# Layer norm, multi-head attention and routed expert feed-forward with final norm

A Trainium2 kernel in raw Bass, and a series of changes to it. Each change is traced through the code, then its result is given.

The kernel runs five hand-written instruction streams that are ordered only by semaphores. It normalises x, transposes it and splits it into high and low parts, then runs 32 attention units (4 batches by 8 head pairs) in which the tensor engine forms scores, the scalar engine exponentiates, the vector engine finds maxima and inverses, and the pool engine sums probabilities and accumulates output shares. The router is worked in between the units and eight experts follow, with a second normalisation at the end. The eight PSUM banks are shared by hand: 0 to 3 for scores, 4 and 5 for maxima, 6 and 7 for projections, outputs and denominators, with `turned`, `turn_bank` and `rows_bank` borrowing banks 4, 5 and 3. Most per-unit SBUF tiles have two slots chosen by `u % 2`.

## The inputs

The reference program's inputs, by name, type and shape:

~~~text
L0_attn_h: float32 [4, 512, 128]
L0_attn_Wq: float32 [128, 1024]
L0_attn_Wk: float32 [128, 1024]
L0_attn_Wv: float32 [128, 1024]
L0_attn_Wo: float32 [1024, 128]
L0_attn_gamma: float32 [128]
L0_attn_beta: float32 [128]
L0_ffn_router_w: float32 [8, 128]
L0_ffn_gate_w: float32 [8, 128, 256]
L0_ffn_gate_b: float32 [8, 256]
L0_ffn_up_w: float32 [8, 128, 256]
L0_ffn_up_b: float32 [8, 256]
L0_ffn_down_w: float32 [8, 256, 128]
L0_ffn_down_b: float32 [8, 128]
~~~

## The kernel

This version passes the check below. Parts that the changes do not touch are left out, as marked.

~~~python
from contextlib import ExitStack
import concourse.bass as bass
from concourse import mybir
ALU = mybir.AluOpType
ACT = mybir.ActivationFunctionType
AX = mybir.AxisListType
F32 = mybir.dt.float32
F32R = mybir.dt.float32r
P = 128
B, S, D = 4, 512, 128
T = B * S
NT = T // P
TB = S // P
DH = 64
NP = 8
E = 8
F = 256
NF = F // P
EPS = 1e-5
SCALE = DH ** -0.5
def layer_kernel(nc: bass.Bass, x, wq, wk, wv, wo, gamma, beta, router_w,
                 gate_w, gate_b, up_w, up_b, down_w, down_b, out):
    xr = x.rearrange("b (t p) d -> p (b t) d", p=P)
    outr = out.rearrange("b (t p) d -> p (b t) d", p=P)
    with ExitStack() as ctx:
        def sb(name, shape, dt=F32):
            return ctx.enter_context(nc.sbuf_tensor(name, shape, dt))
        def sem(name):
            return ctx.enter_context(nc.semaphore(name))
        ident = sb("ident", [P, P])
        ones = sb("ones", [P, P])
        ones_r = sb("ones_r", [P, P], F32R)
        pick = sb("pick", [P, TB])
        rest = sb("rest", [P, NT, D])
        xn = sb("xn", [P, NT, D])
        xt_hi = sb("xt_hi", [P, T], F32R)
        xt_lo = sb("xt_lo", [P, T], F32R)
        gb = sb("gb", [P, 2, D])
        prob = sb("prob", [P, NT, E])
        above = sb("above", [P, NT, E, E])[:, :, :, :]
        rank = sb("rank", [P, NT, E])[:, :, :]
        biast = sb("biast", [P, 2, E * NF])
        bias_now = sb("bias_now", [P, 2, 2, NF])
        down_bias = sb("down_bias", [E, D])
        small = sb("small", [P, 8, NT])
        stats = sb("stats", [P, NT, 6])
        mv = sb("mv", [P, NT, 2])
        stats2 = sb("stats2", [P, NT, 6])
        mv2 = sb("mv2", [P, NT, 2])
        rows = sb("rows", [P, 2, D])
        grow = sb("grow", [1, 2, D])
        rw_hi = sb("rw_hi", [P, E], F32R)
        rw_lo = sb("rw_lo", [P, E], F32R)
        wqk_hi = sb("wqk_hi", [P, 2, NP * P], F32R)
        wqk_lo = sb("wqk_lo", [P, 2, NP * P], F32R)
        wv_hi = sb("wv_hi", [P, NP * P], F32R)
        wv_lo = sb("wv_lo", [P, NP * P], F32R)
        wo_sb = sb("wo_sb", [P, NP, D])
        v_now = sb("v_now", [P, TB, NP * P])
        k_hi = sb("k_hi", [P, 2, S], F32R)
        k_lo = sb("k_lo", [P, 2, S], F32R)
        q_hi = sb("q_hi", [P, 2, S], F32R)
        q_lo = sb("q_lo", [P, 2, S], F32R)
        shift = sb("shift", [P, 2, S], F32R)
        q_top = sb("q_top", [P, 2, P])
        probs = sb("probs", [P, 2, TB, 2, S])
        psums = sb("psums", [P, 3, 2, S])
        o_norm = sb("o_norm", [P, S])
        inv_den = sb("inv_den", [P, S])
        guess = sb("guess", [P, S])
        o_raw = sb("o_raw", [P, 2, S])
        share = sb("share", [P, S])
        w_in = [sb(f"w_in{i}", [P, 2, F])[:, :, :] for i in range(2)]
        w_hi = [sb(f"w_hi{i}", [P, 2, F], F32R)[:, :, :] for i in range(2)]
        w_lo = [sb(f"w_lo{i}", [P, 2, F], F32R)[:, :, :] for i in range(2)]
        wd = [sb(f"wd{i}", [P, NF, D])[:, :, :] for i in range(2)]
        hid = [sb(f"hid{i}", [P, NF, S])[:, :, :] for i in range(2)]
        gated = [sb(f"gated{c}", [P, S])[:, :] for c in range(NF)]
        probt = sb("probt", [E, S])[:, :]
        raw = probs[:, 1, :, :, :].rearrange("p k h s -> p (k h s)")
        wqk = raw[:, 0:2 * NP * P].rearrange("p (a n) -> p a n", a=2)
        wv_in = raw[:, 2 * NP * P:3 * NP * P]
        bias_rows, router_rows = rows[0:2 * E * NF, 0, :], rows[0:E, 1, :]
        psum = ctx.enter_context(nc.psum_tensor("psum", [P, 8, 512], F32))
        sc_bank, mx_bank = 0, 4
        v_bank = k_bank = 6
        q_bank = 7
        o_psum = psum[:, 6, :]
        den_psum = psum[:, 7, :]
        turned = psum[:, mx_bank, 0:P]
        turn_bank = 5
        rows_bank = 3
        gate_bank, down_bank, probt_bank = 0, 4, 6
        x_loaded = [sem(f"x_loaded{b}") for b in range(B)]
        wv_loaded = sem("wv_loaded")
        rows_loaded = sem("rows_loaded")
        wqk_loaded = sem("wqk_loaded")
        wo_loaded = sem("wo_loaded")
        const_made = sem("const_made")
        pick_made = sem("pick_made")
        wv_rounded = sem("wv_rounded")
        wv_split = sem("wv_split")
        wqk_rounded = sem("wqk_rounded")
        w_split = sem("w_split")
        w_split_all = sem("w_split_all")
        stat_step = sem("stat_step")
# ... lines 107 to 162 left out
        UNITS = NP * B
        LAST = UNITS - 1
        def slice_of(u):
            if u == 0:
                return None
            b, j = (u - 1) // NP, (u - 1) % NP
            if j < TB:
                return (TB * b + j, 1) if b else None
            return (TB * (b + 1) + j - TB, 0) if b + 1 < B else None
        def slices_before(u):
            return 2 * TB + sum(slice_of(i) is not None for i in range(u))
        def v_needed(u):
            b, pair = u // NP, u % NP
            return NP * b + (2 * TB if pair >= TB or b == 0 else TB)
        def share_bank(u):
            return 7 if u < LAST - 1 else 6
        block = ctx.enter_context(nc.Block())
        @block.tensor
        def _(pe):
            def turn(b, bank):
                for k in range(TB):
                    pe.wait_ge(xn_ready, TB * b + k + 1)
                    mm = pe.transpose(psum[:, bank, P * k:P * k + P], xn[:, TB * b + k, :], ident[:, :])
                mm.then_inc(xt_turned, 1)
            def turn_rows():
                pe.wait_ge(rows_loaded, 96)
                n = 2 * E * NF
                pe.transpose(psum[:, rows_bank, 0:n], bias_rows, ident[0:n, 0:n])
                pe.transpose(psum[:, rows_bank, 64:64 + E], router_rows, ident[0:E, 0:E])
                for a in range(2):
                    mm = pe.matmul(psum[:, rows_bank, 128 + D * a:128 + D * a + D], ones[0:1, :], grow[:, a, :],
                                   start=True, stop=True)
                mm.then_inc(rows_turned, 1)
            def project_v(t, half, bank):
                cols, tok = slice(512 * half, 512 * half + 512), slice(P * t, P * t + P)
                o = psum[:, bank, :]
                pe.matmul(o, xt_hi[:, tok], wv_hi[:, cols], start=True, stop=False)
                pe.matmul(o, xt_hi[:, tok], wv_lo[:, cols], start=False, stop=False)
                pe.matmul(o, xt_lo[:, tok], wv_hi[:, cols], start=False, stop=True).then_inc(v_ready, 1)
            def route_logits(b, bank):
                pe.wait_ge(xt_lo_ready, b + 1)
                for t in range(TB * b, TB * b + TB):
                    at = E * (t % TB)
                    o, tok = psum[:, bank, at:at + E], slice(P * t, P * t + P)
                    pe.matmul(o, xt_hi[:, tok], rw_hi[:, :], start=True, stop=False)
                    pe.matmul(o, xt_hi[:, tok], rw_lo[:, :], start=False, stop=False)
                    mm = pe.matmul(o, xt_lo[:, tok], rw_hi[:, :], start=False, stop=True)
                mm.then_inc(logits_ready, 1)
            def project(u):
                b, pair = u // NP, u % NP
                tok, cols = slice(S * b, S * b + S), slice(P * pair, P * pair + P)
                if pair == 0:
                    pe.wait_ge(xt_lo_ready, b + 1)
                if u == 0:
                    pe.wait_ge(w_split, 2)
                if u == 2:
                    pe.wait_ge(w_split_all, 1)
                for which, bank in ((1, k_bank), (0, q_bank)):
                    o = psum[:, bank, :]
                    if u >= 3:
                        pe.wait_ge(*((o_copied, u - 2) if which else (inv_ready, 2 * u - 5)))
                    elif u >= 1:
                        pe.wait_ge(lo_ready, 2 * u - which)
                    pe.matmul(o, wqk_hi[:, which, cols], xt_hi[:, tok], start=True, stop=False)
                    pe.matmul(o, wqk_lo[:, which, cols], xt_hi[:, tok], start=False, stop=False)
                    pe.matmul(o, wqk_hi[:, which, cols], xt_lo[:, tok], start=False, stop=True).then_inc(qk_ready, 1)
            def scores_for_max(u, qt):
                par = u % 2
                if qt == 0:
                    pe.wait_ge(hi_ready, 2 * u + 2)
                else:
                    pe.wait_ge(top_ready, 4 * u + qt)
                for h in range(2):
                    of = slice(DH * h, DH * h + DH)
                    mm = pe.matmul(psum[:, mx_bank + h, :], q_hi[of, par, P * qt:P * qt + P], k_hi[of, par, :],
                                   start=True, stop=True)
                mm.then_inc(top_scores, 1)
            def turn_max(u):
                pe.wait_ge(top_ready, 4 * u + 4)
                pe.transpose(turned, q_top[:, u % 2, :], ident[:, :]).then_inc(top_turned, 1)
            def scores(u, kt):
                par, keys = u % 2, slice(P * kt, P * kt + P)
                for n, (of_k, of_q) in enumerate(((k_hi, q_hi), (k_lo, q_hi), (k_hi, q_lo))):
                    for h in range(2):
                        of = slice(DH * h, DH * h + DH)
                        pe.matmul(psum[:, sc_bank + 2 * (kt % 2) + h, :], of_k[of, par, keys], of_q[of, par, :],
                                  start=(n == 0), stop=False)
            def scores_shift(u, kt):
                for h in range(2):
                    of = slice(DH * h, DH * h + DH)
                    mm = pe.matmul(psum[:, sc_bank + 2 * (kt % 2) + h, :], ones_r[of, :], shift[of, u % 2, :],
                                   start=False, stop=True)
                mm.then_inc(scores_ready, 1)
            def values(u, kt):
                pair, par = u % NP, u % 2
                for h in range(2):
                    at = P * pair + DH * h
                    mm = pe.matmul(o_psum[DH * h:DH * h + DH, :], v_now[:, kt, at:at + DH],
                                   probs[:, par, kt, h, :], start=(kt == 0), stop=(kt == TB - 1))
                if kt == TB - 1:
                    mm.then_inc(pv_done, 1)
            def denominators(u):
                pe.wait_ge(sums_ready, u + 1)
                if u >= 1:
                    pe.wait_ge(inv_ready, 2 * u)
                for h in range(2):
                    mm = pe.matmul(den_psum[DH * h:DH * h + DH, :], ones[:, 0:DH], psums[:, u % 2, h, :],
                                   start=True, stop=True)
                mm.then_inc(den_ready, 1)
            def last_denominators():
                pe.wait_ge(part_sums, 2 * LAST + 1)
                pe.wait_ge(inv_ready, 2 * LAST)
                for h in range(2):
                    parts = (psums[:, LAST % 2, h, :], probs[:, LAST % 2, 2, h, :], probs[:, LAST % 2, 3, h, :])
                    for i, part in enumerate(parts):
                        mm = pe.matmul(den_psum[DH * h:DH * h + DH, :], ones[:, 0:DH], part,
                                       start=(i == 0), stop=(i == len(parts) - 1))
                mm.then_inc(den_ready, 1)
            def output_share(u):
                pe.wait_ge(o_ready, u + 1)
                bank = share_bank(u)
                for t in range(TB):
                    mm = pe.matmul(psum[:, bank, P * t:P * t + P], o_norm[:, P * t:P * t + P],
                                   wo_sb[:, u % NP, :], start=True, stop=True)
                mm.then_inc(wo_ready, 1)
            def unit(u):
                more = u + 1 < UNITS
                pe.wait_ge(lo_ready, 2 * u + 2)
                pe.wait_ge(*((probs_ready, 4 * u - 1) if u else (v_kept, 2 * TB)))
                scores(u, 0)
                if u:
                    pe.wait_ge(probs_ready, 4 * u)
                scores(u, 1)
                pe.wait_ge(shift_ready, u + 1)
                scores_shift(u, 0)
                scores_shift(u, 1)
                if 3 <= u <= 5:
                    pe.wait_ge(xt_lo_ready, u - 1)
                if u == 0 or 6 <= u <= 8:
                    pe.wait_ge(logits_kept, u - 4 if u else 1)
                if more:
                    scores_for_max(u + 1, 0)
                    pe.wait_ge(lo_ready, 2 * u + 3)
                if slice_of(u):
                    project_v(*slice_of(u), v_bank)
                if more:
                    pe.wait_ge(lo_ready, 2 * u + 4)
                if u >= 2:
                    output_share(u - 2)
                if more:
                    scores_for_max(u + 1, 1)
                if u >= 1:
                    pe.wait_ge(v_kept, max(slices_before(u + 1), v_needed(u - 1)))
                    for kt in range(TB):
                        values(u - 1, kt)
                    if u >= 2:
                        pe.wait_ge(share_copied, u - 1)
                    denominators(u - 1)
                if more:
                    scores_for_max(u + 1, 2)
                pe.wait_ge(probs_ready, 4 * u + 1)
                scores(u, 2)
                scores_shift(u, 2)
                pe.wait_ge(probs_ready, 4 * u + 2)
                scores(u, 3)
                scores_shift(u, 3)
                if more:
                    scores_for_max(u + 1, 3)
                if u + 2 < UNITS:
                    project(u + 2)
                if more:
                    turn_max(u + 1)
                if 2 <= u <= 4:
                    turn(u - 1, turn_bank)
                if 5 <= u <= 7:
                    route_logits(u - 4, turn_bank)
            def turn_prob(b):
                if b:
                    pe.wait_ge(probt_kept, b)
                for k in range(TB):
                    mm = pe.transpose(psum[0:E, probt_bank, P * k:P * k + P], prob[:, TB * b + k, :], ident[:, :])
                mm.then_inc(probt_turned, 1)
            def routed_bias(b):
                pe.wait_ge(probt_kept, b + 1)
                if b:
                    pe.wait_ge(bias_kept, b)
                for k in range(TB):
                    mm = pe.matmul(psum[:, probt_bank + 1, P * k:P * k + P], probt[:, P * k:P * k + P],
                                   down_bias[:, :], start=True, stop=True)
                mm.then_inc(bias_ready, 1)
# ... lines 353 to 363 left out
            def down(e, par, blk, first):
                n = 4 * e + blk
                pe.wait_ge(hid_ready, 2 * n + 2)
                if not (first and blk < 2):
                    pe.wait_ge(y_added, 4 * n - 4)
                for t in range(TB):
                    for c in range(NF):
                        mm = pe.matmul(psum[:, down_bank + blk % 2, P * t:P * t + P],
                                       hid[blk % 2][:, c, P * t:P * t + P], wd[par][:, c, :],
                                       start=(c == 0), stop=(c == NF - 1))
                mm.then_inc(down_ready, 1)
            def expert(e, par, first):
                pe.wait_ge(w_parted, 2 * e + 2)
                for blk in range(B):
                    for c in range(NF):
                        gate_up(e, par, blk, c, first)
                    if blk:
                        down(e, par, blk - 1, first)
                    elif not first:
                        down(e - 1, 1 - par, B - 1, False)
            pe.wait_ge(const_made, 3)
            turn_rows()
            turn(0, turn_bank)
            project(0)
            for t in range(TB):
                scores_for_max(0, t)
                if t == 0:
                    pe.wait_ge(wv_split, 2)
                for half in range(2):
                    n = 2 * t + half
                    if n == rows_bank:
                        pe.wait_ge(rows_kept, 4)
                    if n >= 4:
                        pe.wait_ge(v_kept, n - 3)
                    project_v(t, half, n % 4)
            turn_max(0)
            project(1)
            route_logits(0, turn_bank)
            for u in range(UNITS):
                unit(u)
            pe.wait_ge(o_copied, LAST)
            pe.wait_ge(probs_ready, 4 * LAST + 4)
            for kt in range(TB):
                values(LAST, kt)
            last_denominators()
            pe.wait_ge(o_copied, LAST + 1)
            output_share(LAST - 1)
            pe.wait_ge(w_parted, 2)
# ... lines 412 to 414 left out
            gate_up(0, 0, 1, 1, True)
            pe.wait_ge(share_copied, LAST)
            output_share(LAST)
            down(0, 0, 0, True)
# ... lines 419 to 423 left out
            pe.wait_ge(prob_ready, 1)
            pe.wait_ge(share_copied, LAST + 1)
            pe.wait_ge(inv_ready, 2 * LAST + 2)
            for blk in range(B):
                for c in range(NF):
                    gate_up(1, 1, blk, c, False)
                turn_prob(blk)
                down(*((1, 1, blk - 1) if blk else (0, 0, B - 1)), False)
                routed_bias(blk)
            with pe.Fori(1, E // 2) as twice:
                for par in range(2):
                    expert(2 * twice + par, par, False)
            down(E - 1, 1, B - 1, False)
        @block.scalar
        def _(act):
            def inverse_root(g, n):
                act.wait_ge(var_ready, n)
                act.activation(small[:, 1, g], small[:, 0, g], ACT.Ln).then_inc(var_log, 1)
                act.wait_ge(var_log, 1 if n == 1 else 2)
                act.activation(small[:, 2, g], small[:, 1, g], ACT.Exp, scale=-0.5).then_inc(root_ready, 1)
            def round_wv(half):
                cols = slice(512 * half, 512 * half + 512)
                act.activation(wv_hi[:, cols], wv_in[:, cols], ACT.Copy).then_inc(wv_rounded, 1)
            def copy_xt(b, bank):
                act.wait_ge(xt_turned, b + 1)
                act.activation(xt_hi[:, S * b:S * b + S], psum[:, bank, :], ACT.Copy).then_inc(xt_hi_ready, 1)
            def keep_v(n, t, half, bank):
                act.wait_ge(v_ready, n + 1)
                act.activation(v_now[:, t % TB, 512 * half:512 * half + 512], psum[:, bank, :], ACT.Copy)\
                   .then_inc(v_kept, 1)
            def keep_logits(b, bank):
                act.wait_ge(logits_ready, b + 1)
                act.activation(prob[:, TB * b:TB * b + TB, :].rearrange("p t e -> p (t e)"),
                               psum[:, bank, 0:TB * E], ACT.Copy).then_inc(logits_kept, 1)
            def upper(u):
                par = u % 2
                act.wait_ge(qk_ready, 2 * u + 1)
                act.activation(k_hi[:, par, :], psum[:, k_bank, :], ACT.Copy).then_inc(hi_ready, 1)
                act.wait_ge(qk_ready, 2 * u + 2)
                act.activation(q_hi[:, par, :], psum[:, q_bank, :], ACT.Copy).then_inc(hi_ready, 1)
            def copy_output(u):
                act.wait_ge(pv_done, u + 1)
                act.activation(o_raw[:, u % 2, :], o_psum, ACT.Copy).then_inc(o_copied, 1)
            def guess_inverse(u):
                act.wait_ge(den_ready, u + 1)
                act.activation(guess[:, :], den_psum, ACT.Ln).then_inc(log_ready, 1)
                act.wait_ge(log_ready, u + 1)
                act.activation(guess[:, :], guess[:, :], ACT.Exp, scale=-1.0).then_inc(guess_ready, 1)
            def copy_share(u):
                act.wait_ge(wo_ready, u + 1)
                if u >= 1:
                    act.wait_ge(added, u)
                act.activation(share[:, :], psum[:, share_bank(u), :], ACT.Copy).then_inc(share_copied, 1)
            def exponent(u, kt):
                act.wait_ge(scores_ready, 4 * u + kt + 1)
                bank = sc_bank + 2 * (kt % 2)
                act.activation(probs[:, u % 2, kt, :, :], psum[:, bank:bank + 2, :], ACT.Exp, scale=SCALE)\
                   .then_inc(probs_ready, 1)
            def unit(u):
                if u >= 2:
                    act.wait_ge(sums_ready, u - 1)
                if u == LAST:
                    act.wait_ge(shifted, 1)
                    act.activation(prob[:, :, :], prob[:, :, :], ACT.Exp).then_inc(exp_ready, 1)
                if u == 1:
                    act.wait_ge(w_split_all, 1)
                exponent(u, 0)
                if slice_of(u):
                    keep_v(slices_before(u), *slice_of(u), v_bank)
                exponent(u, 1)
                if u >= 2:
                    copy_share(u - 2)
                if u >= 1:
                    copy_output(u - 1)
                    guess_inverse(u - 1)
                exponent(u, 2)
                exponent(u, 3)
                if u + 2 < UNITS:
                    upper(u + 2)
                if 2 <= u <= 4:
                    copy_xt(u - 1, turn_bank)
                if 5 <= u <= 7:
                    keep_logits(u - 4, turn_bank)
                if u == 1:
                    inverse_root(slice(TB, NT), 4)
            def gate(e, par, blk, c):
                step = 8 * e + 2 * blk + c
                act.wait_ge(gate_ready, step + 1)
                if not (isinstance(e, int) and e == 0 and blk == 0):
                    act.wait_ge(hid_ready, step - 1)
                act.activation(gated[c], psum[:, gate_bank + 2 * c, :], ACT.Silu,
                               bias=bias_now[:, par, 0, c:c + 1]).then_inc(silu_ready, 1)
            def expert(e, par):
                act.wait_ge(bias_set, e + 1)
                for blk in range(B):
                    for c in range(NF):
                        gate(e, par, blk, c)
            act.dma_start(wv_in, wv).then_inc(wv_loaded, 16)
            act.preload_act_table_set("natural_log_exp_and_others")
            inverse_root(slice(0, TB), 1)
            act.wait_ge(wv_loaded, 16)
            round_wv(0)
            round_wv(1)
            copy_xt(0, turn_bank)
            upper(0)
            act.wait_ge(wqk_loaded, 32)
            act.activation(wqk_hi[:, :, 2 * P:], wqk[:, :, 2 * P:], ACT.Copy).then_inc(wqk_rounded, 1)
            for n in range(2 * TB):
                keep_v(n, n // 2, n % 2, n % 4)
            upper(1)
            keep_logits(0, turn_bank)
            for u in range(UNITS):
                unit(u)
            copy_output(LAST)
            guess_inverse(LAST)
            copy_share(LAST - 1)
            act.wait_ge(bias_set, 1)
            for blk in range(B):
                for c in range(NF):
                    gate(0, 0, blk, c)
                if blk == 1:
                    copy_share(LAST)
            act.wait_ge(bias_set, 2)
            for blk in range(B):
# ... lines 548 to 550 left out
                if blk:
                    act.wait_ge(bias_ready, blk)
                act.activation(probt, psum[0:E, probt_bank, :], ACT.Copy).then_inc(probt_kept, 1)
                if blk == 2:
                    act.wait_ge(base_var, 1)
# ... lines 556 to 560 left out
        def _(dve):
# ... lines 562 to 575 left out
            def roots(g, n):
                nonlocal step
                dve.wait_ge(root_ready, n)
                for out, a, b in ((3, 2, 2), (3, 3, 0), (3, None, None), (2, 2, 3)):
                    if a is None:
                        dve.tensor_scalar(small[:, 3, g], small[:, 3, g], -0.5, 1.5, ALU.mult, ALU.add)\
                           .then_inc(stat_step, 1)
                    else:
                        dve.tensor_tensor(small[:, out, g], small[:, a, g], small[:, b, g], ALU.mult)\
                           .then_inc(stat_step, 1)
                    step += 1
                    dve.wait_ge(stat_step, step)
            def norm(b):
                for t in range(TB * b, TB * b + TB):
                    dve.scalar_tensor_tensor(out=xn[:, t, :], in0=rest[:, t, :], scalar=mv[:, t, 0:1],
                                             in1=small[:, 2, t:t + 1].to_broadcast([P, D]),
                                             op0=ALU.subtract, op1=ALU.mult).then_inc(xn_ready, 1)
            def lower_xt(b, bank):
                dve.wait_ge(xt_hi_ready, b + 1)
                dve.tensor_tensor(xt_lo[:, S * b:S * b + S], psum[:, bank, :],
                                  xt_hi[:, S * b:S * b + S].bitcast(F32), ALU.subtract).then_inc(xt_lo_ready, 1)
            def keep_rows():
                dve.wait_ge(rows_turned, 1)
                dve.tensor_copy(biast[:, :, :].rearrange("p a n -> p (a n)"), psum[:, rows_bank, 0:2 * E * NF])\
                   .then_inc(rows_kept, 1)
                dve.tensor_copy(rw_hi[:, :], psum[:, rows_bank, 64:64 + E]).then_inc(rows_kept, 1)
                dve.tensor_copy(gb[:, :, :].rearrange("p a n -> p (a n)"), psum[:, rows_bank, 128:128 + 2 * D])\
                   .then_inc(rows_kept, 1)
                dve.wait_ge(rows_kept, 3)
                dve.tensor_tensor(rw_lo[:, :], psum[:, rows_bank, 64:64 + E], rw_hi[:, :].bitcast(F32), ALU.subtract)\
                   .then_inc(rows_kept, 1)
            def route_shift():
                dve.wait_ge(logits_kept, B)
                dve.tensor_reduce(small[:, 4, :], prob[:, :, :], AX.X, ALU.max).then_inc(route_step, 1)
                dve.wait_ge(route_step, 1)
                top = small[:, 4, :].unsqueeze(2).to_broadcast([P, NT, E])
                dve.tensor_tensor(prob[:, :, :], prob[:, :, :], top, ALU.subtract).then_inc(shifted, 1)
            inv = small[:, 6, :].unsqueeze(2).to_broadcast([P, NT, E])
            def route_softmax():
                dve.wait_ge(exp_ready, 1)
                dve.tensor_reduce(small[:, 5, :], prob[:, :, :], AX.X, ALU.add).then_inc(route_step, 1)
                dve.wait_ge(route_step, 2)
                dve.reciprocal(small[:, 6, :], small[:, 5, :]).then_inc(route_step, 1)
                dve.wait_ge(route_step, 3)
                dve.tensor_tensor(prob[:, :, :], prob[:, :, :], inv, ALU.mult).then_inc(route_step, 1)
            def route_compare():
                dve.wait_ge(route_step, 4)
                for k in range(E):
                    for lo, hi, op in ((0, k + 1, ALU.is_gt), (k + 1, E, ALU.is_ge)):
                        if hi > lo:
                            other = prob[:, :, k:k + 1].to_broadcast([P, NT, hi - lo])
                            dve.tensor_tensor(above[:, :, lo:hi, k], other, prob[:, :, lo:hi], op)\
                               .then_inc(route_step, 1)
            compared = 4 + 2 * E - 1
            def route_rank():
                dve.wait_ge(route_step, compared)
                dve.tensor_reduce(rank, above, AX.X, ALU.add).then_inc(route_step, 1)
# ... lines 633 to 644 left out
            def add_routed_bias(b):
                dve.wait_ge(bias_ready, b + 1)
                dve.wait_ge(y_added, TB * b + TB)
                part = rest[:, TB * b:TB * b + TB, :].rearrange("p t d -> p (t d)")
                dve.tensor_tensor(part, psum[:, probt_bank + 1, :], part, ALU.add).then_inc(bias_kept, 1)
            def lower(u):
                par = u % 2
                dve.wait_ge(hi_ready, 2 * u + 1)
                dve.tensor_tensor(k_lo[:, par, :], psum[:, k_bank, :], k_hi[:, par, :].bitcast(F32), ALU.subtract)\
                   .then_inc(lo_ready, 1)
                dve.wait_ge(hi_ready, 2 * u + 2)
                dve.tensor_tensor(q_lo[:, par, :], psum[:, q_bank, :], q_hi[:, par, :].bitcast(F32), ALU.subtract)\
                   .then_inc(lo_ready, 1)
            def maximum(u, qt):
                dve.wait_ge(top_scores, 4 * u + qt + 1)
                tops = q_top[:, u % 2, :].rearrange("p (h t) -> p h t", h=2)
                dve.tensor_reduce(tops[:, :, qt], psum[:, mx_bank:mx_bank + 2, :], AX.X, ALU.max).then_inc(top_ready, 1)
            def set_shift(u):
                dve.wait_ge(top_turned, u + 1)
                dve.tensor_tensor(shift[:, u % 2, :].rearrange("p (t q) -> p t q", t=TB),
                                  turned.unsqueeze(1).to_broadcast([P, TB, P]),
                                  pick[:, :].unsqueeze(2).to_broadcast([P, TB, P]), ALU.mult).then_inc(shift_ready, 1)
            def invert(u):
                dve.wait_ge(guess_ready, u + 1)
                if u >= 1:
                    dve.wait_ge(o_ready, u)
                dve.tensor_tensor(inv_den[:, :], den_psum, guess[:, :], ALU.mult).then_inc(inv_ready, 1)
            def invert_more(u):
                dve.wait_ge(inv_ready, 2 * u + 1)
                dve.scalar_tensor_tensor(out=inv_den[:, :], in0=inv_den[:, :], scalar=2.0, in1=guess[:, :],
                                         op0=ALU.subtract, op1=ALU.mult).then_inc(inv_ready, 1)
            def unit(u):
                more = u + 1 < UNITS
                if u == LAST:
                    route_shift()
                    route_softmax()
                    route_compare()
                if more:
                    maximum(u + 1, 0)
                    maximum(u + 1, 1)
                if u == 0:
                    variances(1)
                    variances(2)
                if u == 1:
                    variances(3)
                if u == 2:
                    roots(slice(TB, NT), 2)
                if 2 <= u <= 4:
                    norm(u - 1)
                if more:
                    maximum(u + 1, 2)
                if u >= 1:
                    invert(u - 1)
                if u == LAST:
                    route_rank()
                    route_weights()
                if more:
                    maximum(u + 1, 3)
                if u >= 1:
                    invert_more(u - 1)
                if more:
                    set_shift(u + 1)
                if u + 2 < UNITS:
                    lower(u + 2)
                if 2 <= u <= 4:
                    lower_xt(u - 1, turn_bank)
            def set_bias(e, par):
                if not isinstance(e, int) or e:
                    dve.wait_ge(silu_ready, 8 * e)
                dve.tensor_scalar(bias_now[:, par, :, :], biast[:, :, bass.ds(NF * e, NF)], 0.0, None, ALU.add)\
                   .then_inc(bias_set, 1)
                dve.wait_ge(bias_set, e + 1)
            def multiply(e, par, blk, c):
                step = 8 * e + 2 * blk + c
                dve.wait_ge(silu_ready, step + 1)
                if not (isinstance(e, int) and e == 0 and blk < 2):
                    dve.wait_ge(down_ready, 4 * e + blk - 1)
                dve.scalar_tensor_tensor(out=hid[blk % 2][:, c, :], in0=psum[:, gate_bank + 2 * c + 1, :],
                                         scalar=bias_now[:, par, 1, c:c + 1], in1=gated[c], op0=ALU.add, op1=ALU.mult)\
                   .then_inc(hid_ready, 1)
# ... lines 725 to 753 left out
                for t in range(TB * b, TB * b + TB):
                    dve.bn_aggr(mv2[:, t, :], stats2[:, t, :]).then_inc(base_step, 1)
                dve.wait_ge(base_step, done + 2 * TB)
                return done + 2 * TB
            variances(0)
            roots(slice(0, TB), 1)
            norm(0)
            dve.wait_ge(wqk_loaded, 32)
            dve.tensor_copy(wqk_hi[:, :, 0:2 * P], wqk[:, :, 0:2 * P]).then_inc(w_split, 1)
            dve.wait_ge(w_split, 1)
            dve.tensor_tensor(wqk_lo[:, :, 0:2 * P], wqk[:, :, 0:2 * P], wqk_hi[:, :, 0:2 * P].bitcast(F32),
                              ALU.subtract).then_inc(w_split, 1)
            keep_rows()
            lower_xt(0, turn_bank)
            lower(0)
            dve.wait_ge(pick_made, 2)
            for t in range(TB):
                maximum(0, t)
            set_shift(0)
            lower(1)
            for u in range(UNITS):
                unit(u)
            dve.wait_ge(prob_ready, 1)
            set_bias(0, 0)
            invert(LAST)
            invert_more(LAST)
            done = 0
            for blk in range(B):
                for c in range(NF):
                    multiply(0, 0, blk, c)
                if blk:
                    add_expert(0, blk - 1, True)
                if blk >= 2:
                    done = base_variances(blk - 2, done)
# ... lines 788 to 809 left out
        def _(pool):
            def normalise(u):
                pool.wait_ge(o_copied, u + 1)
                pool.wait_ge(inv_ready, 2 * u + 2)
                if u >= 1:
                    pool.wait_ge(wo_ready, u)
                pool.tensor_tensor(o_norm[:, :], o_raw[:, u % 2, :], inv_den[:, :], ALU.mult).then_inc(o_ready, 1)
            def add_share(u):
                b = u // NP
                pool.wait_ge(share_copied, u + 1)
                if u >= 1:
                    pool.wait_ge(added, u)
                total = xn[:, TB * b:TB * b + TB, :].rearrange("p t d -> p (t d)")
                pool.tensor_tensor(total, total, share[:, :], ALU.subtract).then_inc(added, 1)
            def first_sums(u):
                par = u % 2
                pool.wait_ge(probs_ready, 4 * u + 2)
                if u >= 2:
                    pool.wait_ge(den_ready, u - 1)
                pool.tensor_tensor(psums[:, par, :, :], probs[:, par, 0, :, :], probs[:, par, 1, :, :], ALU.add)\
                    .then_inc(part_sums, 1)
            def other_sums(u):
                par = u % 2
                pool.wait_ge(probs_ready, 4 * u + 4)
                if u >= 1:
                    pool.wait_ge(sums_ready, u)
# ... lines 836 to 840 left out
            def unit(u):
                if u >= 2:
                    normalise(u - 2)
                if u >= 1:
                    other_sums(u - 1)
                first_sums(u)
                if u >= 2:
                    add_share(u - 2)
            def split(twice, par, first):
                e = 2 * twice + par
                pool.wait_ge(w_loaded[par], 48 * twice + 48)
                if not first:
                    pool.wait_ge(gate_ready, 8 * e - 8)
                pool.tensor_tensor(w_hi[par], w_in[par], ones[:, 0:1].unsqueeze(2).to_broadcast([P, 2, F]), ALU.mult)\
                    .then_inc(w_parted, 1)
                pool.wait_ge(w_parted, 2 * e + 1)
                pool.tensor_tensor(w_lo[par], w_in[par], w_hi[par].bitcast(F32), ALU.subtract).then_inc(w_parted, 1)
            pool.memset(ident[:, :], 0.0).then_inc(const_made, 1)
            pool.memset(ones[:, :], 1.0).then_inc(const_made, 1)
            pool.wait_ge(const_made, 2)
            pool.affine_select(out=ident[:, :], in_=ident[:, :], compare_op=ALU.not_equal, fill=1.0,
                               base=0, pattern=[[-1, P]], channel_multiplier=1).then_inc(const_made, 1)
            pool.memset(ones_r[:, :].bitcast(F32), 1.0).then_inc(const_made, 1)
            pool.memset(q_top[:, :, :], 0.0).then_inc(const_made, 1)
            pool.wait_ge(const_made, 5)
            pool.tensor_tensor(pick[:, :], ident[:, 0:TB], ident[:, DH:DH + TB], ALU.add).then_inc(pick_made, 1)
            pool.wait_ge(pick_made, 1)
            pool.tensor_scalar(pick[:, :], pick[:, :], -1.0, None, ALU.mult).then_inc(pick_made, 1)
            pool.wait_ge(xn_ready, TB)
            for half in range(2):
                cols = slice(512 * half, 512 * half + 512)
                pool.wait_ge(wv_rounded, half + 1)
                pool.tensor_tensor(wv_lo[:, cols], wv_in[:, cols], wv_hi[:, cols].bitcast(F32), ALU.subtract)\
                    .then_inc(wv_split, 1)
            pool.wait_ge(wqk_rounded, 1)
            pool.tensor_tensor(wqk_lo[:, :, 2 * P:], wqk[:, :, 2 * P:], wqk_hi[:, :, 2 * P:].bitcast(F32), ALU.subtract)\
                .then_inc(w_split_all, 1)
            split(0, 0, True)
            for u in range(UNITS):
                unit(u)
            normalise(LAST - 1)
            add_share(LAST - 1)
            normalise(LAST)
            add_share(LAST)
            split(0, 1, True)
            with pool.Fori(1, E // 2) as twice:
                for par in range(2):
                    split(twice, par, False)
            pool.wait_ge(base_step, 2 * NT + 5)
            for n, (by, op) in enumerate(((mv2[:, :, 0:1], ALU.subtract), (small[:, 2, :].unsqueeze(2), ALU.mult),
                                          (gb[:, 0:1, :], ALU.mult), (gb[:, 1:2, :], ALU.add))):
                if n:
                    pool.wait_ge(normed, n)
                pool.tensor_tensor(xn[:, :, :], xn[:, :, :], by.to_broadcast([P, NT, D]), op).then_inc(normed, 1)
        @block.sync
        def _(sp):
            def load_expert(e, par):
                sp.dma_start(w_in[par][:, 0, :], gate_w[bass.ds(e, 1), :, :].rearrange("e d f -> d (e f)"))\
                  .then_inc(w_loaded[par], 16)
                sp.dma_start(w_in[par][:, 1, :], up_w[bass.ds(e, 1), :, :].rearrange("e d f -> d (e f)"))\
                  .then_inc(w_loaded[par], 16)
                sp.dma_start(wd[par], down_w[bass.ds(e, 1), :, :].rearrange("e (c p) d -> p (e c) d", p=P))\
                  .then_inc(w_loaded[par], 16)
# ... lines 904 to 942 left out
_INS = ['L0_attn_h', 'L0_attn_Wq', 'L0_attn_Wk', 'L0_attn_Wv', 'L0_attn_Wo', 'L0_attn_gamma', 'L0_attn_beta',
        'L0_ffn_router_w', 'L0_ffn_gate_w', 'L0_ffn_gate_b', 'L0_ffn_up_w', 'L0_ffn_up_b', 'L0_ffn_down_w',
        'L0_ffn_down_b']
_OUTS = [((4, 512, 128), 'float32')]
def kernel(**inputs):
# ... lines 948 to 953 left out
    for name in _INS:
        a = _np.ascontiguousarray(inputs[name])
        arrays[f"in_{name}_dram"] = a
        args.append(nc.dram_tensor(f"in_{name}_dram", a.shape, _mybir.dt.from_np(a.dtype), kind="ExternalInput").ap())
    for i, (shape, dtype) in enumerate(_OUTS):
        dt = _mybir.dt.from_np(_np.dtype(dtype))
        args.append(nc.dram_tensor(f"out_{i}_dram", shape, dt, kind="ExternalOutput").ap())
# ... lines 961 to 965 left out
~~~

## The check

Each version is built for the chip and then run in the instruction-level simulator with its race detector on. The run must end, and the outputs must be finite and agree with the reference within bounds. A version can fail by a data race (a PSUM bank conflict among them), a semaphore race, a deadlock, NaN or inf, wrong values, a read of memory that it has not written, or a refusal by the build. The simulator fills memory that was never written with NaN and refuses most reads of bytes that still belong to an earlier tile.

## Change 1, to the kernel above

~~~diff
--- before.py
+++ after.py
@@ -17,6 +17,7 @@
 F = 256
 NF = F // P
 EPS = 1e-5
+WARM = 18
 SCALE = DH ** -0.5
 def layer_kernel(nc: bass.Bass, x, wq, wk, wv, wo, gamma, beta, router_w,
                  gate_w, gate_b, up_w, up_b, down_w, down_b, out):
@@ -212,7 +213,7 @@
                 b, pair = u // NP, u % NP
                 tok, cols = slice(S * b, S * b + S), slice(P * pair, P * pair + P)
                 if pair == 0:
-                    pe.wait_ge(xt_lo_ready, b + 1)
+                    pe.wait_ge(*((xt_lo_ready, b + 1) if u else (xt_hi_ready, 1)))
                 if u == 0:
                     pe.wait_ge(w_split, 2)
                 if u == 2:
@@ -225,6 +226,8 @@
                         pe.wait_ge(lo_ready, 2 * u - which)
                     pe.matmul(o, wqk_hi[:, which, cols], xt_hi[:, tok], start=True, stop=False)
                     pe.matmul(o, wqk_lo[:, which, cols], xt_hi[:, tok], start=False, stop=False)
+                    if u == 0 and which:
+                        pe.wait_ge(xt_lo_ready, 1)
                     pe.matmul(o, wqk_hi[:, which, cols], xt_lo[:, tok], start=False, stop=True).then_inc(qk_ready, 1)
             def scores_for_max(u, qt):
                 par = u % 2
@@ -381,16 +384,19 @@
                         down(e, par, blk - 1, first)
                     elif not first:
                         down(e - 1, 1 - par, B - 1, False)
-            pe.wait_ge(const_made, 3)
-            turn_rows()
+            pe.wait_ge(const_made, 4)
+            for _ in range(WARM):
+                pe.matmul(psum[:, 2, :], ones_r[:, :], ones_r[:, :].unsqueeze(1).to_broadcast([P, TB, P]),
+                          start=True, stop=True)
             turn(0, turn_bank)
             project(0)
+            turn_rows()
             for t in range(TB):
                 scores_for_max(0, t)
-                if t == 0:
-                    pe.wait_ge(wv_split, 2)
                 for half in range(2):
                     n = 2 * t + half
+                    if t == 0:
+                        pe.wait_ge(wv_split, half + 1)
                     if n == rows_bank:
                         pe.wait_ge(rows_kept, 4)
                     if n >= 4:
@@ -444,6 +450,13 @@
             def round_wv(half):
                 cols = slice(512 * half, 512 * half + 512)
                 act.activation(wv_hi[:, cols], wv_in[:, cols], ACT.Copy).then_inc(wv_rounded, 1)
+            def keep_rows():
+                act.wait_ge(rows_turned, 1)
+                act.activation(biast[:, :, :].rearrange("p a n -> p (a n)"), psum[:, rows_bank, 0:2 * E * NF], ACT.Copy)\
+                   .then_inc(rows_kept, 1)
+                act.activation(rw_hi[:, :], psum[:, rows_bank, 64:64 + E], ACT.Copy).then_inc(rows_kept, 1)
+                act.activation(gb[:, :, :].rearrange("p a n -> p (a n)"), psum[:, rows_bank, 128:128 + 2 * D], ACT.Copy)\
+                   .then_inc(rows_kept, 1)
             def copy_xt(b, bank):
                 act.wait_ge(xt_turned, b + 1)
                 act.activation(xt_hi[:, S * b:S * b + S], psum[:, bank, :], ACT.Copy).then_inc(xt_hi_ready, 1)
@@ -526,6 +539,7 @@
             round_wv(1)
             copy_xt(0, turn_bank)
             upper(0)
+            keep_rows()
             act.wait_ge(wqk_loaded, 32)
             act.activation(wqk_hi[:, :, 2 * P:], wqk[:, :, 2 * P:], ACT.Copy).then_inc(wqk_rounded, 1)
             for n in range(2 * TB):
@@ -594,13 +608,7 @@
                 dve.wait_ge(xt_hi_ready, b + 1)
                 dve.tensor_tensor(xt_lo[:, S * b:S * b + S], psum[:, bank, :],
                                   xt_hi[:, S * b:S * b + S].bitcast(F32), ALU.subtract).then_inc(xt_lo_ready, 1)
-            def keep_rows():
-                dve.wait_ge(rows_turned, 1)
-                dve.tensor_copy(biast[:, :, :].rearrange("p a n -> p (a n)"), psum[:, rows_bank, 0:2 * E * NF])\
-                   .then_inc(rows_kept, 1)
-                dve.tensor_copy(rw_hi[:, :], psum[:, rows_bank, 64:64 + E]).then_inc(rows_kept, 1)
-                dve.tensor_copy(gb[:, :, :].rearrange("p a n -> p (a n)"), psum[:, rows_bank, 128:128 + 2 * D])\
-                   .then_inc(rows_kept, 1)
+            def keep_router_rest():
                 dve.wait_ge(rows_kept, 3)
                 dve.tensor_tensor(rw_lo[:, :], psum[:, rows_bank, 64:64 + E], rw_hi[:, :].bitcast(F32), ALU.subtract)\
                    .then_inc(rows_kept, 1)
@@ -763,12 +771,13 @@
             dve.wait_ge(w_split, 1)
             dve.tensor_tensor(wqk_lo[:, :, 0:2 * P], wqk[:, :, 0:2 * P], wqk_hi[:, :, 0:2 * P].bitcast(F32),
                               ALU.subtract).then_inc(w_split, 1)
-            keep_rows()
             lower_xt(0, turn_bank)
             lower(0)
             dve.wait_ge(pick_made, 2)
             for t in range(TB):
                 maximum(0, t)
+                if t == 0:
+                    keep_router_rest()
             set_shift(0)
             lower(1)
             for u in range(UNITS):
@@ -866,7 +875,7 @@
             pool.tensor_tensor(pick[:, :], ident[:, 0:TB], ident[:, DH:DH + TB], ALU.add).then_inc(pick_made, 1)
             pool.wait_ge(pick_made, 1)
             pool.tensor_scalar(pick[:, :], pick[:, :], -1.0, None, ALU.mult).then_inc(pick_made, 1)
-            pool.wait_ge(xn_ready, TB)
+            pool.wait_ge(w_split, 2)
             for half in range(2):
                 cols = slice(512 * half, 512 * half + 512)
                 pool.wait_ge(wv_rounded, half + 1)
~~~

The change adds WARM matmuls into bank 2, moves turn_rows after project(0), gives three row copies to the scalar engine, and alters the waits on xt_lo_ready, wv_split, const_made and w_split. Two things are to be checked: whether rows_bank holds its rows until keep_rows and keep_router_rest have read them, and whether every matmul of project(0) reads xt_hi and xt_lo only after they are written.

`turn_rows` writes bank 3 and then raises `rows_turned`. `keep_rows` on the scalar engine waits for that 1 and adds three to `rows_kept`; `keep_router_rest` waits for 3 and adds the fourth. The next writer of bank 3 is `project_v` with n = 3, behind `pe.wait_ge(rows_kept, 4)`. Four reads give four increments, so 4 means that all have ended. No circle forms: `keep_rows` follows `upper(0)`, which needs `qk_ready` 2 from `project(0)`, and `keep_router_rest` follows `maximum(0, 0)`, whose scores are queued ahead of n = 3.

`project(0)` passes `xt_hi_ready` at 1, raised by `copy_xt(0, turn_bank)`, before any matmul, so each read of `xt_hi` is covered. The key trip has `which` = 1 and runs first; its third matmul, the first read of `xt_lo`, stands behind `pe.wait_ge(xt_lo_ready, 1)`, raised by `lower_xt(0, turn_bank)`. The query trip follows in the same stream and inherits that wait. The warm-up matmuls read `ones_r` after `const_made` at 4, its memset's increment, and bank 2 is next written by the tensor engine itself at n = 2.

Verdict: it passes the check.

Result: the version passed the check.

## Change 2, to the kernel above

~~~diff
--- before.py
+++ after.py
@@ -288,36 +288,29 @@
             def unit(u):
                 more = u + 1 < UNITS
                 pe.wait_ge(lo_ready, 2 * u + 2)
-                pe.wait_ge(*((probs_ready, 4 * u - 1) if u else (v_kept, 2 * TB)))
+                pe.wait_ge(*((probs_ready, 4 * u) if u else (v_kept, 2 * TB)))
+                if u == 0:
+                    pe.wait_ge(logits_kept, 1)
+                if more:
+                    scores_for_max(u + 1, 0)
                 scores(u, 0)
-                if u:
-                    pe.wait_ge(probs_ready, 4 * u)
+                pe.wait_ge(shift_ready, u + 1)
+                if 3 <= u <= 5:
+                    pe.wait_ge(xt_lo_ready, u - 1)
+                if 6 <= u <= 8:
+                    pe.wait_ge(logits_kept, u - 4)
                 scores(u, 1)
-                pe.wait_ge(shift_ready, u + 1)
                 scores_shift(u, 0)
                 scores_shift(u, 1)
-                if 3 <= u <= 5:
-                    pe.wait_ge(xt_lo_ready, u - 1)
-                if u == 0 or 6 <= u <= 8:
-                    pe.wait_ge(logits_kept, u - 4 if u else 1)
                 if more:
-                    scores_for_max(u + 1, 0)
-                    pe.wait_ge(lo_ready, 2 * u + 3)
+                    scores_for_max(u + 1, 1)
                 if slice_of(u):
+                    pe.wait_ge(o_copied, u)
                     project_v(*slice_of(u), v_bank)
-                if more:
-                    pe.wait_ge(lo_ready, 2 * u + 4)
                 if u >= 2:
                     output_share(u - 2)
-                if more:
-                    scores_for_max(u + 1, 1)
-                if u >= 1:
-                    pe.wait_ge(v_kept, max(slices_before(u + 1), v_needed(u - 1)))
-                    for kt in range(TB):
-                        values(u - 1, kt)
-                    if u >= 2:
-                        pe.wait_ge(share_copied, u - 1)
-                    denominators(u - 1)
+                if u + 2 < UNITS:
+                    project(u + 2)
                 if more:
                     scores_for_max(u + 1, 2)
                 pe.wait_ge(probs_ready, 4 * u + 1)
@@ -328,8 +321,23 @@
                 scores_shift(u, 3)
                 if more:
                     scores_for_max(u + 1, 3)
+                pe.wait_ge(v_kept, v_needed(u))
                 if u + 2 < UNITS:
-                    project(u + 2)
+                    pe.wait_ge(lo_ready, 2 * u + 5)
+                elif u:
+                    pe.wait_ge(o_copied, u)
+                values(u, 0)
+                if u >= 1:
+                    if u + 2 < UNITS:
+                        pe.wait_ge(lo_ready, 2 * u + 6)
+                    else:
+                        pe.wait_ge(share_copied, u - 1)
+                    denominators(u - 1)
+                values(u, 1)
+                pe.wait_ge(probs_ready, 4 * u + 3)
+                values(u, 2)
+                pe.wait_ge(probs_ready, 4 * u + 4)
+                values(u, 3)
                 if more:
                     turn_max(u + 1)
                 if 2 <= u <= 4:
~~~

The change reorders the tensor engine's unit, issuing project(u + 2) before denominators(u - 1), moving values from the following unit into the unit itself, and rearranging several waits. Two things are to be checked: whether the inv_ready count awaited in project(u + 2) is reachable from denominators issued before it, and whether pv_done and o_psum stay consistent with the values(LAST, kt) loop after the units.

In `unit(1)`, `project(3)` awaits `inv_ready` at 2 * 3 - 5 = 1. That increment is `invert(0)`, which needs `guess_ready` 1, hence `den_ready` 1, hence `denominators(0)`, now queued behind `project(3)`. The wait closes a circle.

`values(LAST, kt)` runs inside `unit(LAST)` and again after the loop. The first pass brings `pv_done` to 32 and releases `copy_output(LAST)`; the second writes bank 6 after `o_copied` at 31, so nothing holds it off that copy's read.

Both faults lie behind one in `unit(0)`. `turn_max(0)` leaves its result in `turned`, bank 4, and `set_shift(0)` reads it on the vector engine before raising `shift_ready`. `scores_for_max(1, 0)`, which writes banks 4 and 5, is now queued ahead of `pe.wait_ge(shift_ready, u + 1)`. Ahead of it stand `lo_ready` 2, `v_kept` 8, `logits_kept` 1 and `hi_ready` 4. The furthest vector instruction that the tensor engine has awaited is `maximum(0, 3)`, through `top_ready` 4 in `turn_max(0)`. The write of bank 4 and the read by `set_shift(0)` are unordered.

Verdict: it fails with a data race.

Result: the version failed with a data race.

~~~text
PsumBankConflict: PSUM bank conflict (core 0): PE WRITE(psum) and the earlier DVE READ(psum) both use PSUM bank 4, partitions 0-31, and nothing orders them: the earlier instruction is DVE instruction #31 and engine PE is only synchronized with DVE instructions through #30. Two engines may not access one 2048-byte PSUM bank within the same 32-partition quadrant at the same time, reads included and whether or not their bytes overlap (here partitions 0-127 on DVE and 0-127 on PE): the bank is one single-ported RAM per partition and the hardware does not arbitrate. On trn2 the NEFF runs to completion and NRT reports TRAINIUM_NC_ERROR_TYPE_PSUM_COLLISION (NRT_EXEC_COMPLETED_WITH_ERR, code 1004), a colliding read can return corrupted data and a colliding Activation or DVE write is mostly dropped; measured for every pairing of a PE write, an Activation read or write and a DVE read or write in one block, clean across quadrants and across banks. Order the two with a semaphore wait, or put them on different banks. (neuron-cc's scheduler fences such pairs, in a pass concourse does not run; Tile serializes the accesses to each PSUM bank.)
[cut]
~~~

## Change 3, to the kernel above

~~~diff
--- before.py
+++ after.py
@@ -57,10 +57,10 @@
         wv_lo = sb("wv_lo", [P, NP * P], F32R)
         wo_sb = sb("wo_sb", [P, NP, D])
         v_now = sb("v_now", [P, TB, NP * P])
-        k_hi = sb("k_hi", [P, 2, S], F32R)
-        k_lo = sb("k_lo", [P, 2, S], F32R)
-        q_hi = sb("q_hi", [P, 2, S], F32R)
-        q_lo = sb("q_lo", [P, 2, S], F32R)
+        k_hi = sb("k_hi", [P, 3, S], F32R)
+        k_lo = sb("k_lo", [P, 3, S], F32R)
+        q_hi = sb("q_hi", [P, 3, S], F32R)
+        q_lo = sb("q_lo", [P, 3, S], F32R)
         shift = sb("shift", [P, 2, S], F32R)
         q_top = sb("q_top", [P, 2, P])
         probs = sb("probs", [P, 2, TB, 2, S])
@@ -87,8 +87,8 @@
         q_bank = 7
         o_psum = psum[:, 6, :]
         den_psum = psum[:, 7, :]
-        turned = psum[:, mx_bank, 0:P]
-        turn_bank = 5
+        turned = psum[:, 3, 0:P]
+        turn_bank = 2
         rows_bank = 3
         gate_bank, down_bank, probt_bank = 0, 4, 6
         x_loaded = [sem(f"x_loaded{b}") for b in range(B)]
~~~

The change gives k_hi, k_lo, q_hi and q_lo a third slot, and moves turned to bank 3 and turn_bank to bank 2. Two things are to be checked: whether turn_max writes turned only after the scalar engine has finished reading bank 3, and whether what turn and route_logits leave in turn_bank is read before scores writes bank 2 again.

`turned` is now in bank 3, which `project_v` with n = 7 fills and `keep_v` with n = 7 reads. `turn_max(0)` follows with only `top_ready` 4, a vector count. The last `v_kept` wait ahead of it is 7 - 3 = 4, covering copies n = 0 to 3, so bank 3 is unguarded.

`turn(1, turn_bank)` ends `unit(2)` in bank 2. `scores(3, 1)` rewrites bank 2 after `probs_ready` 12, which is `exponent(2, 3)`; `copy_xt(1, turn_bank)` stands later on the scalar queue and is not covered.

Bank 2 breaks before the units already. `project_v` with n = 6 fills bank 6 % 4 = 2 and `keep_v` reads it there. After `turn_max(0)` and `project(1)`, `route_logits(0, turn_bank)` writes bank 2 behind `lo_ready` 2 and `xt_lo_ready` 1, which reach no copy past n = 3; copy n = 6 needs `v_kept` 7. Write and read are unordered. The Trainium skill's page "PSUM — Partial Sum Buffer" calls the ScalarE queue strict FIFO, so copy n = 6 precedes copy n = 7; which of the two pairs is met first depends on timing, and each alone is a data race.

Verdict: it fails with a data race.

Result: the version failed with a data race.

~~~text
PsumBankConflict: PSUM bank conflict (core 0): PE WRITE(psum) and the earlier Activation READ(psum) both use PSUM bank 2, partitions 0-31, and nothing orders them: the earlier instruction is Activation instruction #16 and engine PE is only synchronized with Activation instructions through #13. Two engines may not access one 2048-byte PSUM bank within the same 32-partition quadrant at the same time, reads included and whether or not their bytes overlap (here partitions 0-127 on Activation and 0-127 on PE): the bank is one single-ported RAM per partition and the hardware does not arbitrate. On trn2 the NEFF runs to completion and NRT reports TRAINIUM_NC_ERROR_TYPE_PSUM_COLLISION (NRT_EXEC_COMPLETED_WITH_ERR, code 1004), a colliding read can return corrupted data and a colliding Activation or DVE write is mostly dropped; measured for every pairing of a PE write, an Activation read or write and a DVE read or write in one block, clean across quadrants and across banks. Order the two with a semaphore wait, or put them on different banks. (neuron-cc's scheduler fences such pairs, in a pass concourse does not run; Tile serializes the accesses to each PSUM bank.)
[cut]
~~~

## Change 4, on top of change 1

~~~diff
--- before.py
+++ after.py
@@ -226,8 +226,6 @@
                         pe.wait_ge(lo_ready, 2 * u - which)
                     pe.matmul(o, wqk_hi[:, which, cols], xt_hi[:, tok], start=True, stop=False)
                     pe.matmul(o, wqk_lo[:, which, cols], xt_hi[:, tok], start=False, stop=False)
-                    if u == 0 and which:
-                        pe.wait_ge(xt_lo_ready, 1)
                     pe.matmul(o, wqk_hi[:, which, cols], xt_lo[:, tok], start=False, stop=True).then_inc(qk_ready, 1)
             def scores_for_max(u, qt):
                 par = u % 2
~~~

The change removes the wait on xt_lo_ready that stood before the third key matmul in project(0), leaving the waits on xt_hi_ready and w_split. Two things are to be checked: whether lower_xt(0) has written xt_lo before project(0) reads it, and whether lower_xt(0) has finished reading turn_bank before scores_for_max(0, 0) writes that bank.

On the vector engine `lower_xt(0, turn_bank)` stands directly after the two `w_split` instructions; it waits for `xt_hi_ready` at 1, writes `xt_lo[:, 0:512]` and raises `xt_lo_ready`. On the tensor engine `project(0)` waits for `xt_hi_ready` at 1 and `w_split` at 2, then issues the key trip. Its third matmul reads `xt_lo[:, tok]` with `tok` = 0 to 512. `w_split` at 2 covers the vector queue up to the instruction just before `lower_xt`, and `xt_hi_ready` releases both engines on the same count. The two matmuls in between await nothing, so the read of `xt_lo` is not ordered behind its write.

`lower_xt` also reads bank 5. `scores_for_max(0, 0)` writes `mx_bank + h`, which is bank 5 for h = 1, behind `hi_ready` 2. That count comes from `upper(0)` on the scalar engine, which awaits only `qk_ready`; `turn_rows` awaits `rows_loaded`. Bank 5 is a second unordered pair, but it is queued after `project(0)`, so the read of `xt_lo` is met first.

Verdict: it fails with a data race.

Result: the version failed with a data race.

~~~text
RaceCondition: Single-core race (core 0)
READ(xt_lo) without proper synchronization with prior op WRITE(xt_lo) which is DVE instruction #20, but this READ is only synchronized with DVE instructions through #19.
Prior Instruction I-4432 : DVE TensorTensor wait:S[xt_hi_ready]>=1 out=[dt.float32r@xt_lo_set:[[2048, 128], [1, 512]]] in=[dt.float32@psum_set+2560:[[4096, 128], [1, 512]], dt.float32@xt_hi_set:[[2048, 128], [1, 512]]] op=AluOpType.subtract  update:S[xt_lo_ready]++1
Current Instruction I-83 :  PE Matmult out=[dt.float32@psum_set+3072:[[4096, 128], [1, 512]]] in=[dt.float32r@xt_lo_set:[[2048, 128], [1, 512]], dt.float32r@wqk_hi_set+1024:[[2048, 128], [1, 128]]] start_tensor_calc=False stop_tensor_calc=True tile_size=(128, 128) tile_position=(0, 0)  update:S[qk_ready]++1
~~~

## Change 5, on top of change 1

~~~diff
--- before.py
+++ after.py
@@ -384,19 +384,16 @@
                         down(e, par, blk - 1, first)
                     elif not first:
                         down(e - 1, 1 - par, B - 1, False)
-            pe.wait_ge(const_made, 4)
-            for _ in range(WARM):
-                pe.matmul(psum[:, 2, :], ones_r[:, :], ones_r[:, :].unsqueeze(1).to_broadcast([P, TB, P]),
-                          start=True, stop=True)
+            pe.wait_ge(const_made, 3)
+            turn_rows()
             turn(0, turn_bank)
             project(0)
-            turn_rows()
             for t in range(TB):
                 scores_for_max(0, t)
+                if t == 0:
+                    pe.wait_ge(wv_split, 2)
                 for half in range(2):
                     n = 2 * t + half
-                    if t == 0:
-                        pe.wait_ge(wv_split, half + 1)
                     if n == rows_bank:
                         pe.wait_ge(rows_kept, 4)
                     if n >= 4:
~~~

The change removes the WARM matmuls, lowers the const_made wait to 3, puts turn_rows before turn(0, turn_bank), and waits once for wv_split at 2. Two things are to be checked: whether the memset of ones_r is ordered before scores_shift reads it, and whether rows_bank keeps its rows until keep_rows and keep_router_rest have read them.

The pool engine raises `const_made` five times: `ident`, `ones`, the `affine_select`, `ones_r`, `q_top`. The tensor engine now awaits 3, which covers the constants that `turn_rows` and `turn` read, `ident` and `ones`. In the lines printed, `ones_r` is now read only by `scores_shift`, first in `unit(0)`. Ahead of that the tensor engine passes `pe.wait_ge(wv_split, 2)`, and the pool engine raises `wv_split` only after its own `pool.wait_ge(const_made, 5)`. So the memset has completed. `shift_ready` 1 gives a second chain, through `pick_made` 2. The single wait at 2 also covers both halves of `wv_lo`.

`turn_rows` writes bank 3 first of all. Then `turn(0, turn_bank)` uses bank 5, `project(0)` banks 6 and 7, `scores_for_max` banks 4 and 5, and `project_v` with n = 0 to 2 banks 0 to 2. The next write of bank 3 is n = 3, behind `pe.wait_ge(rows_kept, 4)`. `keep_rows` adds three and `keep_router_rest` the fourth. The former needs `qk_ready` 2 and `rows_turned` 1, the latter `top_scores` 1, all raised ahead of n = 3.

Verdict: it passes the check.

Result: the version passed the check.

## Change 6, on top of change 1

~~~diff
--- before.py
+++ after.py
@@ -213,7 +213,7 @@
                 b, pair = u // NP, u % NP
                 tok, cols = slice(S * b, S * b + S), slice(P * pair, P * pair + P)
                 if pair == 0:
-                    pe.wait_ge(*((xt_lo_ready, b + 1) if u else (xt_hi_ready, 1)))
+                    pe.wait_ge(xt_lo_ready, b + 1)
                 if u == 0:
                     pe.wait_ge(w_split, 2)
                 if u == 2:
~~~

The change makes project(0) wait for xt_lo_ready instead of xt_hi_ready before its first matmul, and leaves the later xt_lo_ready wait in place. Two things are to be checked: whether the vector engine can reach and finish lower_xt(0) without tensor-engine work queued behind the new wait, and whether xt_lo_ready at 1 implies that copy_xt has written the xt_hi columns project(0) reads.

`lower_xt(0, turn_bank)` awaits `xt_hi_ready` at 1. That comes from `copy_xt(0, turn_bank)`, which awaits `xt_turned` at 1, raised by the last transpose of `turn(0, turn_bank)`, and this stands ahead of `project(0)` on the tensor queue. Between the new wait and the retained `pe.wait_ge(xt_lo_ready, 1)` lie the `w_split` wait and two key matmuls. Neither matmul has a `then_inc`, so no other engine can be held by their delay; `qk_ready` first rises on the matmul behind the retained wait, as in the version it starts from. No circle is added.

The subtract in `lower_xt` reads `xt_hi[:, 0:512]` after `xt_hi_ready` 1 and raises `xt_lo_ready` with its own result. A count of 1 therefore stands for two finished writes, `copy_xt` and then `lower_xt`, over the 512 columns that `tok` selects when b = 0. Every matmul of both trips follows the new wait. The retained wait asks for the same count 1, already reached, and blocks nothing. For b = 1 to 3 the expression gives `b + 1` before and after.

Verdict: it passes the check.

Result: the version passed the check.
